# A change to a kernel

A Trainium2 kernel in raw Bass for eight cores. Each change is traced through the code before it is run; then its result is given, and at the end why.

## The inputs

From the reference program:

~~~python
kernel_name = 'mk_prb_d1_jaxref_1024_4d715f'
def setup_inputs(seed: int = 0):
    np.random.seed(seed)
    _w = jnp.asarray
    def _L0_attn_setup():
        import jax, jax.numpy as jnp
        import numpy as np
        NUM_HEADS = 16
        EPS = 1e-05
        key = jax.random.key(seed)
        ks = jax.random.split(key, 9)
        B, S, D = (2, 2048, 1024)
        s = 1.0 / np.sqrt(D)
        return {'x': jax.random.normal(ks[0], (B, S, D), dtype=jnp.float32), 'Wq': jax.random.uniform(ks[1], (D, D), jnp.float32, -s, s), 'bq': jax.random.uniform(ks[2], (D,), jnp.float32, -s, s), 'Wk': jax.random.uniform(ks[3], (D, D), jnp.float32, -s, s), 'bk': jax.random.uniform(ks[4], (D,), jnp.float32, -s, s), 'Wv': jax.random.uniform(ks[5], (D, D), jnp.float32, -s, s), 'bv': jax.random.uniform(ks[6], (D,), jnp.float32, -s, s), 'Wo': jax.random.uniform(ks[7], (D, D), jnp.float32, -s, s), 'bo': jax.random.uniform(ks[8], (D,), jnp.float32, -s, s)}
    _L0_attn_in = _L0_attn_setup()
    def _L0_ffn_setup():
        import jax, jax.numpy as jnp
        import numpy as np
        LN_EPS = 1e-12
        key = jax.random.key(seed)
        ks = jax.random.split(key, 8)
        B, S, H, I, E = (4, 2048, 1024, 4096, 8)
        sH = 1.0 / np.sqrt(H)
        sI = 1.0 / np.sqrt(I)
        return {'hidden_states': jax.random.normal(ks[0], (B, S, H), dtype=jnp.float32), 'Wr': jax.random.uniform(ks[1], (E, H), jnp.float32, -sH, sH), 'W1': jax.random.uniform(ks[2], (E, H, I), jnp.float32, -sH, sH), 'b1': jax.random.uniform(ks[3], (E, I), jnp.float32, -sH, sH), 'Wo': jax.random.uniform(ks[4], (I, H), jnp.float32, -sI, sI), 'bo': jax.random.uniform(ks[5], (H,), jnp.float32, -sI, sI), 'gamma': jnp.ones((H,), jnp.float32), 'beta': jnp.zeros((H,), jnp.float32)}
    _L0_ffn_in = _L0_ffn_setup()
    _d = {
        "L0_attn_x": _L0_attn_in["x"],
        "L0_attn_Wq": _L0_attn_in["Wq"],
        "L0_attn_bq": _L0_attn_in["bq"],
        "L0_attn_Wk": _L0_attn_in["Wk"],
        "L0_attn_bk": _L0_attn_in["bk"],
        "L0_attn_Wv": _L0_attn_in["Wv"],
        "L0_attn_bv": _L0_attn_in["bv"],
        "L0_attn_Wo": _L0_attn_in["Wo"],
        "L0_attn_bo": _L0_attn_in["bo"],
        "L0_ffn_Wr": _L0_ffn_in["Wr"],
        "L0_ffn_W1": _L0_ffn_in["W1"],
        "L0_ffn_b1": _L0_ffn_in["b1"],
        "L0_ffn_Wo": _L0_ffn_in["Wo"],
        "L0_ffn_bo": _L0_ffn_in["bo"],
        "L0_ffn_gamma": _L0_ffn_in["gamma"],
        "L0_ffn_beta": _L0_ffn_in["beta"],
    }
    _x0 = _d["L0_attn_x"]
    _d["L0_attn_x"] = jax.random.normal(jax.random.fold_in(jax.random.key(seed), 1), (4, 4096, 1024), dtype=_x0.dtype)
    del _x0
    return _d
~~~

## The kernel

This version passes the check below. Parts that the changes do not touch are left out, as marked.

~~~python
import numpy as np
import ml_dtypes
from contextlib import ExitStack
import concourse.bass as bass
import concourse.mybir as mybir
from concourse.bass_utils import run_bass_kernel_spmd
F32 = mybir.dt.float32
BF16 = mybir.dt.bfloat16
I32 = mybir.dt.int32
AF = mybir.ActivationFunctionType
ALU = mybir.AluOpType
AX = mybir.AxisListType.X
# ... lines 13 to 17 left out
NP = 8
CAPS = [296, 288, 284, 272, 264, 260, 256, 256]
BASE = [sum(CAPS[:r]) for r in range(NE + 1)]
NSLOT = BASE[NE]
NBLK = NSLOT // 128
NPASS = 8
XA = [(0, 296, 584)[r % 3] for r in range(NE)]
XR = 868
HR = 768
EPS1 = 1e-5
EPS3 = 1e-12
def groups_first():
    out = []
    for k in range(3):
        out.append([("Q", k), ("K", k), ("K", 4 + k), ("V", k), ("NQ", k), ("NK", k),
                    ("V", 4 + k), ("NK", 4 + k)])
# ... lines 34 to 39 stand in the diff
    out += [("NK", i) for i in range(4, 8)] + [("V", 6), ("V", 7)]
    if g == 1:
        out.append(("RT", 0))
    return out
def n_units(kind):
    return 8 if kind in ("Q", "K", "V") else 1
def base_of(g):
    return 32 * g + (1 if g >= 2 else 0)
def index_of(g):
    seq = [x for blk in groups_first() for x in blk] if g == 0 else groups_fill(g)
    return {key: base_of(g) + i for i, key in enumerate(seq)}
# ... lines 51 to 57 stand in the diff
    for i in range(0, len(seq), 2):
        two = tuple(seq[i:i + 2])
        kind = two[0][0]
        for part in range(n_parts(kind)):
            for phase in range(2):
                runs += [(two, part, phase, u) for u in range(n_steps(kind))]
        runs.append(None)
    def spread(rate):
        plan, at, credit = [[] for _ in range(128)], 0, 0.0
        for n in range(124):
            credit = min(credit + rate, 3.0)
            if at < len(runs) and runs[at] is None:
                at += 1
                continue
            while at < len(runs) and runs[at] and credit >= 1 and len(plan[n]) < 2:
                if plan[n] and plan[n][-1][:3] != runs[at][:3]:
                    break
                plan[n].append(runs[at])
                at += 1
                credit -= 1
        return plan, at >= len(runs) - 1
    rate = 1.0
    while not spread(rate)[1]:
        rate += 0.01
    return spread(rate)[0]
def build():
    nc = bass.Bass("TRN2", target_bir_lowering=False)
    x_h = nc.dram_tensor("xseq", [S, D], F32, kind="ExternalInput").ap()
    wq_h = nc.dram_tensor("wq_c", [NP, 128, 1024], F32, kind="ExternalInput").ap()
    wk_h = nc.dram_tensor("wk_c", [NP, 128, 1024], F32, kind="ExternalInput").ap()
# ... lines 88 to 121 left out
    with ctx:
# ... lines 123 to 125 left out
        constf = sb(ctx, "constf", 161, F32)
# ... lines 127 to 133 left out
        four = constf[:, 145:153]
# ... lines 135 to 142 left out
        bn = [part(12) for j in range(2)]
# ... lines 144 to 151 left out
        bnx = part(12)
# ... lines 153 to 159 left out
        mk = part(1)
        msw = part(1)
        msi = sb(ctx, "msi", 1, I32)
# ... lines 163 to 168 stand in the diff
        idxg = sb(ctx, "idxg", NBLK, I32)
        idxs = sb(ctx, "idxs", NBLK, I32)
        st_x = ExitStack()
# ... lines 172 to 175 left out
        O_u = sb(st_a, "O_u", 16 * 1024, BF16)
        wo = sb(st_a, "wo", 8 * 1024, BF16)
# ... lines 178 to 239 left out
        V = [None, None]
        KT[0] = sb(st_b, "KT0", S, BF16)
        QT[0] = sb(st_b, "QT0", T, BF16)
        V[0] = sb(st_b, "V0", 32 * 192, BF16)
# ... lines 244 to 248 left out
        V[1] = sb(st_c, "V1", 32 * 192, BF16)
# ... lines 250 to 253 left out
        xnb = [sb(st_c, f"xnb{j}", D, BF16) for j in range(2)]
        xt = [sb(st_c, f"xt{j}", D, F32) for j in range(6)]
        st_c.close()
# ... lines 257 to 266 stand in the diff
        hT = sb(st_b, "hT", 32 * HR, BF16)
        bo2s = sb(st_b, "bo2s", D, F32)
        w1r += [sb(st_b, f"w1r{j}", 2048, BF16) for j in range(4, 8)]
# ... lines 270 to 277 left out
        fb = [ps(pa, f"fb{j}", 512, F32) for j in range(2)]
# ... lines 279 to 289 left out
        def sem(name):
            return E(nc.semaphore(name))
# ... lines 292 to 294 left out
        s_bos = sem("s_bos")
# ... lines 296 to 312 left out
        s_F = sem("s_F")
        s_E = sem("s_E")
# ... lines 315 to 318 left out
        s_P = sem("s_P")
# ... lines 320 to 323 left out
        s_O = sem("s_O")
# ... lines 325 to 333 left out
        s_wo = sem("s_wo")
# ... lines 335 to 337 left out
        s_op = sem("s_op")
        s_ob = sem("s_ob")
        s_rl = sem("s_rl")
        s_os = sem("s_os")
# ... lines 342 to 347 stand in the diff
        f_lp = sem("f_lp")
        f_ix = sem("f_ix")
        f_g = [sem(f"f_g{j}") for j in range(3)]
# ... lines 351 to 366 left out
        f_all = [f_li, f_lp, f_ix, *f_g, f_T, f_X, *f_w, f_Z, f_G, f_Y, f_Ye, f_x, f_xa, f_be, *f_rb, *f_xg,
                 f_vs, f_sq, f_o, *f_sc]
# ... lines 369 to 380 stand in the diff
                    out_se[f] = n_se
                else:
# ... lines 383 to 389 stand in the diff
                    if (part, phase, u) == (n_parts(two[0][0]) - 1, 1, n_steps(two[0][0]) - 1):
                        at.setdefault(n, []).extend(two)
            done_at.append(at)
# ... lines 393 to 410 left out
        def pe_times():
            at, now = {("T", b): 0.0 for b in range(3)}, 0.0
            for e in range(NE):
                outs = [(b, oc) for b in blocks_of_step(e) for oc in range(32)]
                for ic in range(32):
                    now += CAPS[e] / 300
                    at["Z", e * 32 + ic] = now
                    if ic % 8 == 4 and ic // 8 >= 1 and ic // 8 - 1 < len(loads_of_step(e)):
# ... lines 419 to 428 left out
        def pool_order():
# ... lines 430 to 437 left out
            return [what for _, what in sorted(todo, key=lambda x: x[0])]
# ... lines 439 to 444 left out
        def _(sy):
            for i in range(32):
                row = (i // 2) * 128 + (T if i % 2 else 0)
                if i >= 6:
                    sy.wait_ge(s_np if i % 2 else s_nm, i // 2 - 2)
                sy.dma_start(out=xt[i % 6][:, :], in_=x_h[row:row + 128, :]).then_inc(s_xl[i % 6], 16)
            sy.wait_ge(s_to, 16)
            sy.dma_start(out=iota, in_=iota_c[:, :]).then_inc(s_io, 16)
            sy.wait_ge(s_F, n_groups)
            sy.dma_start(out=bos[:, :], in_=bo_h[:, :]).then_inc(s_bos, 16)
            sy.wait_ge(s_wo2c, 16 * 16)
            for c in range(16):
# ... lines 457 to 469 stand in the diff
            if b >= 3:
                ge.wait_ge(f_T, b - 2)
# ... lines 472 to 496 left out
                out=w1r[k % 8][:, :], out_offset=None, in_=w1bf[:, :],
                in_offset=bass.IndirectOffsetOnAxis(widx[:, k:k + 1], 0)).then_inc(f_w[k % 8], 16)
# ... lines 499 to 506 stand in the diff
                    gp_gather_xe(ge, i)
                elif what == "X":
                    gp_gather_x(ge, i)
                elif what == "SC":
# ... lines 511 to 514 left out
        def _(ge):
# ... lines 516 to 520 left out
            ge.memset(V[0][:, :].rearrange("p (c s) -> p c s", s=192)[:, :, 64:128], 1.0).then_inc(s_ms, 1)
# ... lines 522 to 525 left out
            for t in range(16):
# ... lines 527 to 530 left out
                ge.tensor_scalar(out=xnb[j][:, :], in0=xt[(2 * t + 1) % 6][:, :], scalar1=rsp[j][:, 1:2],
                                 scalar2=nmp[j][:, 1:2], op0=ALU.mult, op1=ALU.add).then_inc(s_np, 1)
# ... lines 533 to 535 left out
            ge.wait_ge(s_np, 16)
            ge.memset(V[1][:, :].rearrange("p (c s) -> p c s", s=192)[:, :, 64:128], 1.0).then_inc(s_ms, 1)
            def cast_w1(k):
# ... lines 539 to 556 stand in the diff
                        ge.dma_start(out=wo[:, lo:lo + 2048], in_=wo_h[:, lo:lo + 2048]).then_inc(s_wo, 16)
            ge.wait_ge(s_ix, 1)
            for r in range(NE):
# ... lines 560 to 565 stand in the diff
                ge.wait_ge(s_xns[j], 16 * 8)
            ge.wait_ge(s_O, 32)
            for j in range(4):
# ... lines 569 to 578 stand in the diff
            with ge.If(n > 1):
                with ge.Fori(1, n) as _p:
                    for j in range(3):
# ... lines 582 to 591 left out
                    ge.wait_ge(f_ix, 1)
# ... lines 593 to 607 left out
        def te_hidden(te, e, ic):
            z = e * 32 + ic
            k = z // 2
            if ic == 0:
                te.wait_ge(f_X, -(-BASE[e + 1] // 128))
            if ic % 2 == 0:
# ... lines 614 to 616 left out
            for kc in range(8):
                lo = kc * XR + XA[e]
                ins = te.matmul(zp[z % 2][:, 0:CAPS[e]],
                                w1r[k % 8][:, kc * 256 + (ic % 2) * 128:kc * 256 + (ic % 2 + 1) * 128],
                                xeT[:, lo:lo + CAPS[e]],
                                start=(kc == 0), stop=(kc == 7))
            ins.then_inc(f_Z, 1)
        def te_out(te, b, ic):
            if ic == 0:
# ... lines 626 to 628 left out
            lo = ic * HR + (b * 128) % HR
            for hb in range(2):
                ins = te.matmul(yp[b % 2][:, hb * 512:(hb + 1) * 512], hT[:, lo:lo + 128],
                                wo2[:, ic * 1024 + hb * 512:ic * 1024 + (hb + 1) * 512],
                                start=(ic == 0), stop=(ic == 31))
            if ic == 31:
                ins.then_inc(f_Y, 1)
# ... lines 636 to 642 stand in the diff
                    te_hidden(te, e, ic)
                    if ic % 8 == 4 and ic // 8 >= 1 and ic // 8 - 1 < len(ins_b):
                        te_block_in(te, ins_b[ic // 8 - 1])
                    for b, oc in outs[ic * len(outs) // 32:(ic + 1) * len(outs) // 32]:
# ... lines 647 to 652 left out
            for hb in range(2):
                for ic in range(32):
                    lo = ic * HR + (b * 128) % HR
                    ins = te.matmul(yp[b % 2][:, hb * 512:(hb + 1) * 512], hT[:, lo:lo + 128],
                                    wo2[:, ic * 1024 + hb * 512:ic * 1024 + (hb + 1) * 512],
                                    start=(ic == 0), stop=(ic == 31))
                ins.then_inc(f_Y, 1)
        @block.tensor
        def _(te):
            def unit(key, u):
                kind, i = key
                f = idx[0][key]
                bank = fb[f % 2]
                w = wqkv[0]
                if u == 0 and f >= 2:
                    if f - 2 in out_ve:
                        te.wait_ge(s_E, out_ve[f - 2])
                    else:
                        te.wait_ge(s_E0, out_se[f - 2])
                if kind in ("Q", "K"):
                    off = 0 if kind == "Q" else 1024
                    ins = te.matmul(bank[:, :], w[:, off + u * 128:off + (u + 1) * 128],
                                    xnT[:, u * S + i * 512:u * S + (i + 1) * 512],
                                    start=(u == 0), stop=(u == 7))
                elif kind == "V":
                    j = u // 2
                    for kc in range((u % 2) * 4, (u % 2) * 4 + 4):
                        tok = (4 * i + j) * 128
                        ins = te.matmul(bank[:, j * 128:(j + 1) * 128],
# ... lines 682 to 684 left out
                else:
                    te.wait_ge(s_sqr, squares_upto(0, key))
                    sl = square_slot(0, key)
                    ins = te.matmul(bank[:, :], bones[:, :], sqq[:, sl * 512:(sl + 1) * 512],
                                    start=True, stop=True)
                if u == n_units(kind) - 1:
                    ins.then_inc(s_F, 1)
            halves = [0]
            def step(g, two, part, phase, u):
                kind = two[0][0]
                last = u == n_steps(kind) - 1
                w = wqkv[g % 2]
                if u == 0:
                    if phase == 0 and part == 0:
                        te.wait_ge(s_E, out_ve[idx[g][two[0]] - 1])
                        if kind in ("NQ", "NK"):
# ... lines 701 to 706 stand in the diff
                    for b, (_, i) in enumerate(two):
                        r0 = 64 * ((b + phase + part) % 2)
                        r1 = r0 + 64
                        if kind in ("Q", "K"):
                            off = (0 if kind == "Q" else 1024) + u * 128
                            ins = te.matmul(fb[b][:, :], w[r0:r1, off:off + 128],
                                            xnT[r0:r1, u * S + i * 512:u * S + (i + 1) * 512],
                                            start=(phase == 0 and u == 0), stop=(phase == 1 and last))
                        elif kind == "V":
                            tok = (4 * i + part) * 128
                            ins = te.matmul(fb[b][:, part * 128:(part + 1) * 128],
# ... lines 718 to 723 stand in the diff
                                            start=(phase == 0), stop=(phase == 1))
                        else:
                            sl = square_slot(g, (kind, i))
                            ins = te.matmul(fb[b][:, :], bones[r0:r1, :], sqq[r0:r1, sl * 512:(sl + 1) * 512],
                                            start=(phase == 0), stop=(phase == 1))
                        if last and phase == 1 and part == n_parts(kind) - 1 and (kind != "V" or k == 7):
                            ins.then_inc(s_F, 1)
                if last and phase == 0:
# ... lines 732 to 734 left out
            first = groups_first()
# ... lines 736 to 792 left out
            def copied(f):
                if f > seen[0]:
                    if f in out_ve:
                        te.wait_ge(s_E, out_ve[f])
# ... lines 797 to 799 left out
            def scores(n):
                g, r = divmod(n, 128)
                qt, c = divmod(r, 32)
                copied(idx[g][("Q", qt)])
                copied(idx[g][("K", c // 4)])
                if n >= 2:
                    te.wait_ge(s_P, n - 1)
# ... lines 807 to 812 left out
            def values(n, rows, h, x):
                c = n % 32
                lo = rows * 64
                first = rows == 0 if h == x else rows == 1
                return te.matmul(acc[h][:, :],
                                 V[(n // 128) % 2][lo:lo + 64, c * 192 + h * 64:c * 192 + h * 64 + 128],
                                 P[n % 6][lo:lo + 64, h * 512:(h + 1) * 512],
                                 start=(c == 0 and first), stop=(c == 31 and not first))
# ... lines 821 to 827 stand in the diff
                                        oneR[h * 64:h * 64 + 64, tt * 128:(tt + 1) * 128],
                                        oneB[h * 64:h * 64 + 64, tt * 3 * NBLK:(tt + 1) * 3 * NBLK],
                                        start=(tt == 0), stop=(tt == 15))
                if k == 3:
                    ins.then_inc(s_lp, 1)
# ... lines 833 to 836 left out
            for key in first[3][6:]:
                project(key)
            for p in range(513):
                n = 2 * p
# ... lines 841 to 847 stand in the diff
                if n + 2 < 1024:
                    te.wait_ge(s_P, n + 1)
                    scores(n + 2)
                if fresh:
                    for two, part, phase, u in plan[0]:
                        step(g + 1, two, part, phase, u)
                    te.wait_ge(s_P, n + 2)
                    scores(n + 3)
                    for two, part, phase, u in plan[1]:
                        step(g + 1, two, part, phase, u)
                    te.wait_ge(s_cp, a // 32)
                if a >= 0:
                    te.wait_ge(s_P, a + 2)
                    copied(idx[a // 128][("V", (a % 32) // 4)])
# ... lines 862 to 867 left out
                if not fresh:
                    for two, part, phase, u in plan[0]:
                        step(g + 1, two, part, phase, u)
                    if n + 3 < 1024:
                        te.wait_ge(s_P, n + 2)
# ... lines 873 to 877 left out
                    values(a + 1, 0, 1 - x, x)
                    values(a + 1, 1, x, x).then_inc(s_V, 1)
# ... lines 880 to 894 stand in the diff
                    for hb in range(2):
                        ins = te.matmul(yp[tt % 2][:, hb * 512:(hb + 1) * 512],
                                        O_u[:, tt * 1024 + g * 128:tt * 1024 + (g + 1) * 128],
                                        wo[:, g * 1024 + hb * 512:g * 1024 + (hb + 1) * 512],
                                        start=(g == 0), stop=(g == 7))
                ins.then_inc(s_op, 1)
# ... lines 901 to 917 left out
        def se_block_in(se, b):
# ... lines 919 to 922 left out
            lo = XA[e] + 128 * b - BASE[e]
# ... lines 924 to 926 left out
            se.activation(out=view[:, :, lo:lo + n], in_=src[:, :, 0:n], func=AF.Copy).then_inc(f_X, 1)
        def se_gelu(se, e, ic):
            z = e * 32 + ic
            se.wait_ge(f_Z, z + 1)
            lo, cap = BASE[e] % HR, CAPS[e]
            n = min(cap, HR - lo)
            bias = b1s[:, e * 32 + ic:e * 32 + ic + 1]
            if n < cap:
                se.activation(out=hT[:, ic * HR:ic * HR + cap - n], in_=zp[z % 2][:, n:cap],
                              func=AF.Gelu, bias=bias)
            se.activation(out=hT[:, ic * HR + lo:ic * HR + lo + n], in_=zp[z % 2][:, 0:n],
                          func=AF.Gelu, bias=bias).then_inc(f_G, 1)
        def se_ffn(se, first):
            for e in range(NE):
                ins_b = loads_of_step(e)
# ... lines 942 to 951 stand in the diff
            for k in range(3):
                j = (NBLK - 3 + k) % 2
# ... lines 954 to 957 left out
        def _(se):
            for dst, src in [(constf, cf_c), (constb, cb_c)]:
# ... lines 960 to 963 left out
            first = groups_first()
            def project(key):
                kind, i = key
                if kind not in ("Q", "K"):
                    return
                f = idx[0][key]
                dst, bias = (QT[0], bqs[:, 0:1]) if kind == "Q" else (KT[0], bks[:, 0:1])
                slot = 0 if kind == "Q" else 1 if i < 4 else 2
                se.wait_ge(s_F, f + 1)
                if i % 4 >= 1:
                    se.wait_ge(s_F, idx[0][{0: ("NQ", i - 1), 1: ("NK", i - 1), 2: ("NK", i - 1)}[slot]] + 1)
                se.activation(out=sqq[:, slot * 512:(slot + 1) * 512], in_=fb[f % 2][:, :],
                              func=AF.Square, bias=bias).then_inc(s_sqr, 1)
                se.activation(out=dst[:, i * 512:(i + 1) * 512], in_=fb[f % 2][:, :],
                              func=AF.Identity, bias=bias).then_inc(s_E0, 1)
            for i in range(20):
# ... lines 980 to 987 left out
                if i >= 8:
                    k, j = divmod(i - 8, 4)
                    for key in first[k][2 * j:2 * j + 2]:
# ... lines 991 to 1008 left out
            for key in first[3]:
                project(key)
            se.wait_ge(s_np, 16)
            for n in range(1024):
# ... lines 1013 to 1016 left out
                    se.wait_ge(s_V, n // 2 - 2)
                se.wait_ge(s_S, n + 1)
# ... lines 1019 to 1035 stand in the diff
                    se_block_in(se, tt - 11)
            o_apply(15)
            n = se.value_load(npi[0:1, 0:1])
# ... lines 1039 to 1045 left out
        def ve_onehot(ve, link, R, B):
# ... lines 1047 to 1053 left out
            ve.tensor_scalar(out=b4[:, :, 1, :], in0=b4[:, :, 0, :], scalar1=rowid, scalar2=None, op0=ALU.mult)
            return ve.tensor_tensor(out=b4[:, :, 2, :], in0=b4[:, :, 0, :],
                                    in1=iota[:, 0:16].unsqueeze(2).to_broadcast([128, 16, NBLK]), op=ALU.mult)
        def ve_lists(ve, link, total, tok, out):
            link(ve.scalar_tensor_tensor(out=tok[:, :], in0=total[:, 2 * NBLK:3 * NBLK], scalar=128.0,
                                         in1=total[:, NBLK:2 * NBLK], op0=ALU.mult, op1=ALU.add))
            link(ve.scalar_tensor_tensor(out=out[:, :], in0=total[:, 0:NBLK], scalar=-float(T), in1=tok[:, :],
                                         op0=ALU.mult, op1=ALU.add))
            link(ve.tensor_scalar(out=idxs[:, :], in0=out[:, :], scalar1=float(T), scalar2=None, op0=ALU.add))
            ve.tensor_copy(out=idxg[:, :], in_=tok[:, :]).then_inc(f_ix, 1)
        def ve_rsqrt(ve, link, out, var):
            link(ve.tensor_scalar(out=out[:, :].bitcast(I32), in0=var[:, :].bitcast(I32),
# ... lines 1066 to 1072 left out
        def ve_x(ve, link, b):
# ... lines 1074 to 1084 left out
            ve.scalar_tensor_tensor(out=xb[b % 3][:, :], in0=xg[j][:, :], scalar=rsx[j][:, :], in1=bo2s[:, :],
                                    op0=ALU.mult, op1=ALU.add).then_inc(f_x, 1)
            ve.wait_ge(f_rb[j], 16 * (b // 2 + 1))
            ve.tensor_tensor(out=rb[j][:, :], in0=rb[j][:, :], in1=xg[j][:, :], op=ALU.add).then_inc(f_xa, 1)
            ve.wait_ge(f_xa, b + 1)
            ve.tensor_tensor(out=rb[j][:, :], in0=rb[j][:, :], in1=bes[:, :], op=ALU.add).then_inc(f_be, 1)
        def ve_ffn(ve, link):
            ve_x(ve, link, 0)
            for b in range(NBLK):
                j = b % 2
                row = xb[b % 3]
                last = b == NBLK - 1
# ... lines 1097 to 1099 left out
                for h in range(2):
                    lo = h * 512
                    if last or h == 0:
                        ve.wait_ge(f_Y, b + 1 + (h if last else 0))
# ... lines 1104 to 1108 left out
                        ve.wait_ge(f_Ye, b + 1 + (h if last else 0))
# ... lines 1110 to 1115 left out
                else:
                    link(ins)
                    link(ve.tensor_scalar(out=sd[j][:, :], in0=mv[j][:, 1:2], scalar1=EPS3, scalar2=None,
                                          op0=ALU.add))
                    ve_rsqrt(ve, link, rs[j], sd[j])
                link(ve.scalar_tensor_tensor(out=row[:, :], in0=row[:, :], scalar=mv[j][:, 0:1],
                                             in1=gas[:, :], op0=ALU.subtract, op1=ALU.mult))
# ... lines 1123 to 1126 left out
                ve.scalar_tensor_tensor(out=row[:, :], in0=row[:, :], scalar=rs[j][:, :],
                                        in1=rb[j][:, :], op0=ALU.mult, op1=ALU.add).then_inc(f_o, 1)
        @block.vector
        def _(ve):
            chain = [0]
            def link(ins):
                ins.then_inc(s_d, 1)
                chain[0] += 1
                ve.wait_ge(s_d, chain[0])
            def copy_out(g, key):
                kind, i = key
                f = idx[g][key]
                bank = fb[(f - base_of(g)) % 2]
                ve.wait_ge(s_F, f + 1)
                if kind == "Q":
                    ve.tensor_scalar(out=QT[g % 2][:, i * 512:(i + 1) * 512], in0=bank[:, :],
                                     scalar1=bqs[:, g:g + 1], scalar2=None, op0=ALU.add).then_inc(s_E, 1)
                elif kind == "K":
                    ve.tensor_scalar(out=KT[g % 2][:, i * 512:(i + 1) * 512], in0=bank[:, :],
                                     scalar1=bks[:, g:g + 1], scalar2=None, op0=ALU.add).then_inc(s_E, 1)
                elif kind == "V":
                    ve.tensor_copy(
# ... lines 1149 to 1154 stand in the diff
                    col = i if kind == "NQ" else 4 + i
                    ve.reduce_max(out=mx[:, col:col + 1], in_=bank[:, :], axis=AX).then_inc(s_E, 1)
            def square(src, lo, hi, slot):
                ve.tensor_tensor(out=sqq[:, slot * 512:slot * 512 + hi - lo], in0=src[:, lo:hi],
                                 in1=src[:, lo:hi], op=ALU.mult).then_inc(s_sqr, 1)
            def bound(g):
                f = max(idx[g][("NK", 7)], idx[g][("NQ", 3)])
                ve.wait_ge(s_E, out_ve[f])
                ve.reduce_max(out=mq[:, :], in_=mx[:, 0:4], axis=AX)
                link(ve.reduce_max(out=mk[:, :], in_=mx[:, 4:12], axis=AX))
                link(ve.tensor_tensor(out=mq[:, :], in0=mq[:, :], in1=mk[:, :], op=ALU.mult))
# ... lines 1166 to 1168 left out
                link(ve.tensor_scalar(out=msi[:, :], in0=mq[:, :].bitcast(I32), scalar1=0.5,
                                      scalar2=532487669.0, op0=ALU.mult, op1=ALU.add))
                if g >= 2:
                    ve.wait_ge(s_P, 128 * (g - 1))
                ve.tensor_scalar(out=negm[g % 2][:, :], in0=msi[:, :].bitcast(F32), scalar1=-0.13125,
                                 scalar2=None, op0=ALU.mult).then_inc(s_ng, 1)
            ve.memset(epsA[:, :], EPS1)
            ve.memset(epsC[:, :], EPS3)
            first = groups_first()
            def prologue(key):
                if key[0] not in ("Q", "K"):
                    copy_out(0, key)
            for i in range(19):
                t = i - 1
                if 0 <= t < 16:
# ... lines 1184 to 1190 left out
                    ve.scalar_tensor_tensor(out=nmp[j][:, :], in0=mean, scalar=-1.0, in1=rsp[j][:, :],
                                            op0=ALU.mult, op1=ALU.mult).then_inc(s_nr, 1)
# ... lines 1193 to 1255 left out
            def slots(step):
                if step == 0:
                    ve.wait_ge(s_E, out_ve[idx[1][("RT", 0)]])
# ... lines 1259 to 1320 left out
                else:
# ... lines 1322 to 1324 left out
                    link(ve.scalar_tensor_tensor(out=srow[:, :], in0=sblk[:, :], scalar=-128.0,
                                                 in1=dsel[:, :], op0=ALU.mult, op1=ALU.add))
                    ve.sem_inc(s_dst, 1)
            def drain(q):
                ve.wait_ge(s_V, 16 * (q + 1))
                if q >= 1:
                    ve.wait_ge(s_O, q)
                ve.tensor_copy(out=stAB[:, :], in_=accAB[:, :]).then_inc(s_cp, 1)
            def divide(q, step):
                g, qt = divmod(q, 4)
                if step == 0:
                    ve.wait_ge(s_cp, q + 1)
                    ve.tensor_copy(out=sums[0:64, :], in_=stA[64:128, :])
                    link(ve.tensor_copy(out=sums[64:128, :], in_=stB[0:64, :]))
                elif step <= 4:
                    lo = (step - 1) * 128
                    link(ve.reciprocal(out=rec[:, lo:lo + 128], in_=sums[:, lo:lo + 128]))
                elif step == 5:
                    ve.tensor_tensor(out=stA[0:64, :], in0=stA[0:64, :], in1=rec[0:64, :], op=ALU.mult)
                    link(ve.tensor_tensor(out=stB[64:128, :], in0=stB[64:128, :], in1=rec[64:128, :],
                                          op=ALU.mult))
                else:
                    view = O_u[:, :].rearrange("p (t g c) -> p t g c", g=8, c=128)
                    ve.tensor_scalar(out=view[0:64, 4 * qt:4 * qt + 4, g, :],
                                     in0=stA[0:64, :].rearrange("p (t c) -> p t c", c=128),
                                     scalar1=bvs[0:64, g:g + 1], scalar2=None, op0=ALU.add)
                    ve.tensor_scalar(out=view[64:128, 4 * qt:4 * qt + 4, g, :],
# ... lines 1352 to 1357 stand in the diff
                ve.wait_ge(s_xns[j], 16 * 8)
            ve.wait_ge(s_nm, 16)
            ve.wait_ge(s_np, 16)
# ... lines 1361 to 1366 left out
            for n in range(1024):
# ... lines 1368 to 1372 left out
                if q >= 1 and c in steps_at:
                    divide(q - 1, steps_at[c])
                if n in slots_at:
                    slots(slots_at[n])
# ... lines 1377 to 1389 stand in the diff
                        if key == ("K", 7):
                            ve.wait_ge(s_E, out_ve[f])
                            square(QT[(g + 1) % 2], 0, 2048, 0)
                        if key == ("NQ", 3):
                            square(KT[(g + 1) % 2], 0, 2048, 0)
                        if key == ("NK", 3):
# ... lines 1396 to 1434 stand in the diff
                with ve.Fori(1, n) as _p:
                    meet(ve)
# ... lines 1437 to 1506 left out
~~~

## The check

Each version is built for the chip and then run in the instruction-level simulator with its race detector on. The run must end, and the outputs must be finite and agree with the reference within bounds. A version can fail by a data race, a semaphore race, a deadlock, NaN or inf, wrong values, a read of memory that it has not written, or a refusal by the build. The simulator fills memory that was never written with NaN and refuses most reads of bytes that still belong to an earlier tile. The race detector takes semaphore waits and drains, with what follows from them, as order. Queue order serves between TensorE's matmuls and transposes, except in the row-tile case below; on another engine it does not order a compute instruction's write after an earlier compute instruction's read, whatever the distance. It also counts as data races, when nothing orders them, two engines on one PSUM bank and 32-partition quadrant, reads included; two matmuls from different row tiles of one tiling mode into one bank and quadrant; and two Pool instructions in which different Q7 cores both read or both write the same 16 partitions, the cores being counted from each operand's start partition. A wait on an engine's compute instruction covers its earlier compute instructions. Most reads of SBUF or PSUM bytes last written under another tensor's name are refused, padding included.

## Change 1, to the kernel above

~~~diff
--- before.py
+++ after.py
@@ -34,6 +34,8 @@
     out.append([("Q", 3), ("K", 3), ("K", 7), ("NQ", 3), ("NK", 3), ("NK", 7), ("V", 3), ("V", 7)])
     return out
 def groups_fill(g):
+    if g == NP:
+        return [("O", i) for i in range(16)]
     out = [("Q", i) for i in range(4)] + [("K", i) for i in range(8)]
     out += [("V", 0), ("V", 1)] + [("NQ", i) for i in range(4)] + [("V", 2), ("V", 3)]
     out += [("NK", i) for i in range(4)] + [("V", 4), ("V", 5)]
@@ -51,7 +53,15 @@
 def n_parts(kind):
     return {"V": 4, "RT": 2}.get(kind, 1)
 def n_steps(kind):
-    return {"Q": 8, "K": 8, "V": 2}.get(kind, 1)
+    return {"Q": 8, "K": 8, "V": 2, "O": 8}.get(kind, 1)
+def output_plan():
+    plan = [[] for _ in range(128)]
+    for tt in range(8):
+        two = (("O", 2 * tt), ("O", 2 * tt + 1))
+        for phase in range(2):
+            for u in range(8):
+                plan[55 + 9 * tt + 4 * phase + u // 2].append((two, 0, phase, u))
+    return plan
 def fill_plan(g):
     seq = groups_fill(g + 1)
     runs = []
@@ -163,6 +173,8 @@
         negm = [part(1) for j in range(2)]
         srow = part(16)
         sblk = part(16)
+        mv8, rs8, nm8 = constf[:, 128:144], constf[:, 145:153], constf[:, 153:161]
+        va4, ta4, tb4 = bnx[:, 0:4], bnx[:, 4:8], bnx[:, 8:12]
         npi = sb(ctx, "npi", 1, I32)
         widx = sb(ctx, "widx", NE * 16, I32)
         bidx = sb(ctx, "bidx", NE, I32)
@@ -257,10 +269,10 @@
         st_b.close()
         st_b = ExitStack()
         rt = [None] * 16
-        for j in range(7, 16):
+        for j in (0, 1, 2, 3, 4, 5, 6, 7, 13):
             rt[j] = sb(st_b, f"rt{j}", D, F32)
         bos = sb(st_b, "bos", D, F32)
-        for j in (5, 6, 4, 0, 1, 2, 3):
+        for j in (14, 15, 12, 8, 9, 10, 11):
             rt[j] = sb(st_b, f"rt{j}", D, F32)
         st_b.close()
         st_b = ExitStack()
@@ -342,6 +354,8 @@
         s_osq = sem("s_osq")
         s_or = sem("s_or")
         s_oa = sem("s_oa")
+        s_or8 = sem("s_or8")
+        s_pa = sem("s_pa")
         s_rs = [sem(f"s_rs{j}") for j in range(3)]
         s_gb = sem("s_gb")
         f_li = sem("f_li")
@@ -369,12 +383,12 @@
         b_in = sem("b_in")
         b_go = sem("b_go")
         b_out = sem("b_out")
-        idx = [index_of(g) for g in range(NP)]
-        plans = [fill_plan(g) for g in range(NP - 1)]
+        idx = [index_of(g) for g in range(NP + 1)]
+        plans = [fill_plan(g) for g in range(NP - 1)] + [output_plan()]
         n_groups = base_of(NP)
         pos_last = {g: max(idx[g].values()) for g in range(NP)}
         out_ve, out_se, n_ve, n_se = {}, {}, 0, 0
-        for g in range(NP):
+        for g in range(NP + 1):
             for key, f in sorted(idx[g].items(), key=lambda kv: kv[1]):
                 if g == 0 and key[0] in ("Q", "K"):
                     n_se += 1
@@ -383,7 +397,7 @@
                     n_ve += 1
                     out_ve[f] = n_ve
         done_at = []
-        for g in range(NP - 1):
+        for g in range(NP):
             at = {}
             for n in range(128):
                 for two, part, phase, u in plans[g][n]:
@@ -457,13 +471,16 @@
                 sy.wait_ge(s_P, 128 * (NP - 1) + 6 * c + 1)
                 sy.dma_start(out=wo2[:, c * 2048:(c + 1) * 2048], in_=wo2bf[c]).then_inc(s_wo2, 16)
             for tt in range(16):
-                sy.wait_ge(s_oa, tt + 1)
-                grp = 0 if tt < 5 else 1 if tt < 12 else 2
+                if tt < 8:
+                    sy.wait_ge(s_pa, tt + 1)
+                else:
+                    sy.wait_ge(s_oa, tt - 7)
+                grp = 0 if 8 <= tt < 12 else 1 if tt <= 12 else 2
                 sy.dma_start(out=res_scr[tt * 128:(tt + 1) * 128, :], in_=rt[tt][:, :]).then_inc(s_rs[grp], 16)
-                if tt == 8:
-                    sy.wait_ge(s_rs[0], 16 * 5)
+                if tt == 14:
+                    sy.wait_ge(s_rs[1], 16 * 9)
                     sy.dma_start(out=bo2s[:, :], in_=bo2_h[:, :]).then_inc(s_gb, 16)
-            sy.wait_ge(s_op, 16)
+            sy.wait_ge(s_op, 8)
             sy.dma_start(out=gas[:, :], in_=ga_h[:, :]).then_inc(s_gb, 16)
             sy.dma_start(out=bes[:, :], in_=be_h[:, :]).then_inc(s_gb, 16)
         def gp_gather_xe(ge, b):
@@ -499,8 +516,9 @@
         def gp_ffn(ge, first):
             for what, i in pool_order():
                 if first and (what, i) == ("X", 0):
-                    ge.wait_ge(s_rs[1], 16 * 7)
-                    ge.wait_ge(s_rs[2], 16 * 4)
+                    ge.wait_ge(s_rs[0], 16 * 4)
+                    ge.wait_ge(s_rs[1], 16 * 9)
+                    ge.wait_ge(s_rs[2], 16 * 3)
                 if what == "W":
                     gp_weights(ge, i)
                 elif what == "XE":
@@ -539,18 +557,23 @@
                 if k >= 4:
                     ge.wait_ge(s_w1c[k % 4], 16 * (k // 4))
                 ge.dma_start(out=w1bf[k * 128:(k + 1) * 128, :], in_=w1_h[k]).then_inc(s_w1c[k % 4], 16)
-            for g in range(NP):
+            def apply_rows(tt):
+                ge.tensor_scalar(out=rt[tt][:, :], in0=rt[tt][:, :], scalar1=rs8[:, tt:tt + 1],
+                                 scalar2=nm8[:, tt:tt + 1], op0=ALU.mult, op1=ALU.add).then_inc(s_pa, 1)
+            for g in range(NP - 1):
                 if g + 2 < NP:
                     ge.wait_ge(s_F, pos_last[g] + 1)
                     load_w(g + 2)
-                for c in range(18):
-                    ge.wait_ge(s_P, 128 * g + 7 * c + 1)
-                    i = 18 * g + c
+                for c in range(21):
+                    i = 21 * g + c
+                    if i >= 144:
+                        break
+                    ge.wait_ge(s_P, 128 * g + 6 * c + 1)
                     if i < 96 and i % 6 == 5:
                         ge.dma_start(out=wo2bf[i // 6], in_=wo2_h[i // 6]).then_inc(s_wo2c, 16)
                     else:
                         cast_w1(i - min((i + 1) // 6, 16))
-                    if g == 2 and c % 4 == 3:
+                    if g == 2 and c % 4 == 3 and c < 16:
                         if c == 3:
                             ge.wait_ge(s_rt, 16)
                         lo = 2048 * (c // 4)
@@ -560,6 +583,9 @@
                 ge.indirect_dma_start(
                     out=b1s[:, r * 32:(r + 1) * 32], out_offset=None, in_=b1_h[:, :],
                     in_offset=bass.IndirectOffsetOnAxis(bidx[:, r:r + 1], 0)).then_inc(s_b1, 16)
+            ge.wait_ge(s_or8, 1)
+            for tt in range(4):
+                apply_rows(tt)
             ge.wait_ge(f_ix, 1)
             n = ge.value_load(npi[0:1, 0:1])
             for j in range(2):
@@ -569,10 +595,13 @@
                 ge.wait_ge(s_w1c[j], 16 * 32)
             for k in range(4):
                 gp_weights(ge, k)
-            ge.wait_ge(s_op, 4)
+            ge.wait_ge(s_F, base_of(NP + 1))
             for b in range(3):
                 gp_gather_xe(ge, b)
-            ge.wait_ge(s_rs[0], 16 * 5)
+            ge.wait_ge(s_or8, 2)
+            for tt in range(4, 8):
+                apply_rows(tt)
+            ge.wait_ge(s_rs[0], 16 * 4)
             for k in range(4, 8):
                 gp_weights(ge, k)
             gp_ffn(ge, True)
@@ -636,7 +665,7 @@
         def te_ffn(te, first):
             for e in range(NE):
                 if first and e == 1:
-                    te.wait_ge(s_ob, 16)
+                    te.wait_ge(s_ob, 8)
                 outs = [(b, ic) for b in blocks_of_step(e) for ic in range(32)]
                 ins_b = loads_of_step(e)
                 for ic in range(32):
@@ -701,6 +730,10 @@
                             te.wait_ge(s_sqr, squares_upto(g, two[-1]))
                         if kind == "RT":
                             te.wait_ge(s_oh, 1)
+                        if kind == "O":
+                            te.wait_ge(s_wo, 16 * 4)
+                            te.wait_ge(f_ix, 1)
+                            te.wait_ge(s_O, 29 + two[0][1] // 8)
                     elif phase == 1:
                         te.wait_ge(s_H, halves[0])
                 for k in range(u * 4, u * 4 + 4) if kind == "V" else range(1):
@@ -718,6 +751,11 @@
                                             xnT[r0:r1, k * S + tok:k * S + tok + 128],
                                             w[r0:r1, 2048 + k * 128:2048 + (k + 1) * 128],
                                             start=(phase == 0 and k == 0), stop=(phase == 1 and k == 7))
+                        elif kind == "O":
+                            ins = te.matmul(fb[b][:, :],
+                                            O_u[r0:r1, (i // 2) * 1024 + u * 128:(i // 2) * 1024 + (u + 1) * 128],
+                                            wo[r0:r1, u * 1024 + (i % 2) * 512:u * 1024 + (i % 2 + 1) * 512],
+                                            start=(phase == 0 and u == 0), stop=(phase == 1 and last))
                         elif kind == "RT":
                             m = ones if part else up
                             ins = te.matmul(fb[b][:, part * 128:(part + 1) * 128], m[r0:r1, :], oh[r0:r1, :],
@@ -821,7 +859,7 @@
             def lists(k):
                 if k == 0:
                     te.wait_ge(s_li, 1)
-                    te.wait_ge(s_E, n_ve)
+                    te.wait_ge(s_E, out_ve[n_groups - 1])
                 for tt in range(4 * k, 4 * k + 4):
                     for h in range(2):
                         ins = te.matmul(fb[h][:, 0:3 * NBLK],
@@ -841,7 +879,7 @@
                 a = n - 2
                 g, r = divmod(n, 128)
                 x = (p + 1) % 2
-                plan = [plans[g][r], plans[g][r + 1]] if g < NP - 1 else [[], []]
+                plan = [plans[g][r], plans[g][r + 1]] if g < NP else [[], []]
                 if r == 0 and g < NP - 1:
                     te.wait_ge(s_w[(g + 1) % 2], 48 * ((g + 1) // 2 + 1))
                 fresh = a >= 0 and a % 32 == 0 and a > 0
@@ -880,15 +918,15 @@
                 if not fresh:
                     for two, part, phase, u in plan[1]:
                         step(g + 1, two, part, phase, u)
-                if g == NP - 1 and 40 <= r < 48:
-                    lists((r - 40) // 2)
+                if g == NP - 1 and 34 <= r < 42:
+                    lists((r - 34) // 2)
             te.wait_ge(s_wo, 16 * 4)
             te.wait_ge(s_E, n_ve)
             te.wait_ge(s_cp, 32)
-            for tt in range(16):
+            for tt in range(8, 16):
                 te.wait_ge(s_O, 29 + tt // 4)
-                if tt >= 2:
-                    te.wait_ge(s_ob, tt - 1)
+                if tt >= 10:
+                    te.wait_ge(s_ob, tt - 9)
                 else:
                     te.wait_ge(s_P, 1024)
                 for g in range(8):
@@ -942,10 +980,9 @@
                 for ic in range(32):
                     if first and e == 0 and ic == 0:
                         se.wait_ge(s_b1, 16 * NE)
-                        se.wait_ge(s_rs[0], 16 * 5)
-                        se.wait_ge(s_rs[1], 16 * 7)
-                    if first and e == 0 and ic == 13:
-                        se.wait_ge(s_rs[2], 16 * 4)
+                        se.wait_ge(s_rs[1], 16 * 9)
+                    if first and e == 0 and ic == 20:
+                        se.wait_ge(s_rs[2], 16 * 3)
                     se_gelu(se, e, ic)
                     if ic % 8 == 4 and ic // 8 >= 1 and ic // 8 - 1 < len(ins_b):
                         se_block_in(se, ins_b[ic // 8 - 1])
@@ -1019,17 +1056,17 @@
                 se.activation(out=P[n % 6][:, :], in_=sc[n % 2][:, :], func=AF.Exp,
                               bias=negm[g % 2][:, :], scale=0.125).then_inc(s_P, 1)
             def o_apply(tt):
-                se.wait_ge(s_or, tt + 1)
+                se.wait_ge(s_or, tt - 7)
                 se.activation(out=rt[tt][:, :], in_=rt[tt][:, :], func=AF.Identity,
                               bias=nmr[tt % 2][:, :], scale=rs[tt % 2][:, :]).then_inc(s_oa, 1)
-            for tt in range(17):
+            for tt in range(8, 17):
                 if tt < 16:
-                    se.wait_ge(s_ob, tt + 1)
+                    se.wait_ge(s_ob, tt - 7)
                     se.activation(out=rt[tt][:, :], in_=rt[tt][:, :], func=AF.Relu).then_inc(s_rl, 1)
-                if tt >= 2:
+                if tt >= 10:
                     o_apply(tt - 2)
-                if tt >= 1:
-                    se.wait_ge(s_os, tt)
+                if tt >= 9:
+                    se.wait_ge(s_os, tt - 8)
                     se.activation(out=sd[(tt - 1) % 2][:, :], in_=mv[(tt - 1) % 2][:, 1:2], func=AF.Sqrt,
                                   bias=epsA[:, :]).then_inc(s_osq, 1)
                 if 11 <= tt < 14:
@@ -1149,6 +1186,11 @@
                         out=V[g % 2][:, :].rearrange("p (c h d) -> p c h d", h=3, d=64)[
                             :, 4 * i:4 * i + 4, 0:3:2, :],
                         in_=bank[:, :].rearrange("p (c h d) -> p c h d", h=2, d=64)).then_inc(s_E, 1)
+                elif kind == "O":
+                    lo = (i % 2) * 512
+                    ve.wait_ge(s_bos, 16)
+                    ve.tensor_tensor(out=rt[i // 2][:, lo:lo + 512], in0=bank[:, :], in1=bos[:, lo:lo + 512],
+                                     op=ALU.add).then_inc(s_E, 1)
                 elif kind == "RT":
                     ve.tensor_copy(out=pc[:, :], in_=bank[:, 0:256]).then_inc(s_E, 1)
                 else:
@@ -1352,6 +1394,27 @@
                                      in0=stB[64:128, :].rearrange("p (t c) -> p t c", c=128),
                                      scalar1=bvs[64:128, g:g + 1], scalar2=None,
                                      op0=ALU.add).then_inc(s_O, 1)
+            def rows_early(tt):
+                ve.wait_ge(s_E, out_ve[idx[NP]["O", 2 * tt + 1]])
+                link(ve.tensor_scalar(out=rt[tt][:, :], in0=rt[tt][:, :], scalar1=0.0, scalar2=None, op0=ALU.max))
+                ve.bn_stats(out=bn[tt % 2][:, 0:6], in_=rt[tt][:, 0:512])
+                link(ve.bn_stats(out=bn[tt % 2][:, 6:12], in_=rt[tt][:, 512:1024]))
+                link(ve.bn_aggr(out=mv8[:, 2 * tt:2 * tt + 2],
+                                in_=bn[tt % 2][:, :].rearrange("p (c s) -> p c s", s=6)))
+            def roots_early(k):
+                m2 = mv8[:, 8 * k:8 * k + 8].rearrange("p (t s) -> p t s", s=2)
+                out = rs8[:, 4 * k:4 * k + 4]
+                link(ve.tensor_scalar(out=va4, in0=m2[:, :, 1], scalar1=EPS1, scalar2=None, op0=ALU.add))
+                link(ve.tensor_scalar(out=out.bitcast(I32), in0=va4.bitcast(I32),
+                                      scalar1=-0.5, scalar2=1597463007.0, op0=ALU.mult, op1=ALU.add))
+                for _ in range(3):
+                    link(ve.tensor_tensor(out=ta4, in0=out, in1=out, op=ALU.mult))
+                    link(ve.tensor_tensor(out=ta4, in0=ta4, in1=va4, op=ALU.mult))
+                    link(ve.tensor_scalar(out=tb4, in0=ta4, scalar1=-0.5, scalar2=1.5,
+                                          op0=ALU.mult, op1=ALU.add))
+                    link(ve.tensor_tensor(out=out, in0=out, in1=tb4, op=ALU.mult))
+                ve.scalar_tensor_tensor(out=nm8[:, 4 * k:4 * k + 4], in0=m2[:, :, 0], scalar=-1.0, in1=out,
+                                        op0=ALU.mult, op1=ALU.mult).then_inc(s_or8, 1)
             steps_at = {3: 0, 6: 1, 9: 2, 12: 3, 15: 4, 18: 5, 20: 6}
             slots_at = {128 + 32 * (s // 4) + 23 + 2 * (s % 4): s for s in range(18)}
             for j in range(2):
@@ -1377,13 +1440,13 @@
                 if g == NP - 1 and r == 22:
                     ve.wait_ge(s_io, 16)
                     ve_onehot(ve, link, oneR, oneB).then_inc(s_li, 1)
-                if g == NP - 1 and r == 56:
+                if g == NP - 1 and r == 46:
                     ve.wait_ge(s_lp, 1)
                     link(ve.tensor_copy(out=lsum[:, :], in_=fb[0][:, 0:3 * NBLK]))
                     link(ve.tensor_tensor(out=lsum[:, :], in0=lsum[:, :], in1=fb[1][:, 0:3 * NBLK],
                                           op=ALU.add))
                     ve_lists(ve, link, lsum, ltok, lout)
-                if g < NP - 1:
+                if g < NP:
                     for key in done_at[g].get(r, []):
                         copy_out(g + 1, key)
                         f = idx[g + 1][key]
@@ -1396,39 +1459,46 @@
                             square(KT[(g + 1) % 2], 2048, 4096, 0)
                         if key == ("NK", 7):
                             bound(g + 1)
+                        if key[0] == "O" and key[1] % 2 == 1 and key[1] < 15:
+                            rows_early(key[1] // 2)
+                        if key == ("O", 7):
+                            roots_early(0)
             drain(31)
             def o_add(tt):
-                ve.wait_ge(s_op, tt + 1)
+                ve.wait_ge(s_op, tt - 7)
                 ve.tensor_tensor(out=rt[tt][:, :], in0=yp[tt % 2][:, :], in1=bos[:, :],
                                  op=ALU.add).then_inc(s_ob, 1)
             def o_scale(tt):
-                ve.wait_ge(s_osq, tt + 1)
-                if tt >= 2:
-                    ve.wait_ge(s_oa, tt - 1)
+                ve.wait_ge(s_osq, tt - 7)
+                if tt >= 10:
+                    ve.wait_ge(s_oa, tt - 9)
                 link(ve.reciprocal(out=rs[tt % 2][:, :], in_=sd[tt % 2][:, :]))
                 ve.scalar_tensor_tensor(out=nmr[tt % 2][:, :], in0=mv[tt % 2][:, 0:1], scalar=-1.0,
                                         in1=rs[tt % 2][:, :], op0=ALU.mult, op1=ALU.mult).then_inc(s_or, 1)
-            for step in range(5):
+            for step in range(3):
                 divide(31, step)
             ve.wait_ge(s_bos, 16)
-            for tt in range(17):
-                if tt < 16:
+            o_add(8)
+            for step in range(3, 7):
+                divide(31, step)
+            for tt in range(8, 17):
+                if 8 < tt < 16:
                     o_add(tt)
-                if tt == 0:
-                    divide(31, 5)
-                    divide(31, 6)
-                if tt >= 2:
+                if tt == 9:
+                    rows_early(7)
+                    roots_early(1)
+                if tt >= 10:
                     o_scale(tt - 2)
-                if tt >= 1:
+                if tt >= 9:
                     t = tt - 1
-                    ve.wait_ge(s_rl, t + 1)
+                    ve.wait_ge(s_rl, t - 7)
                     ve.bn_stats(out=bn[t % 2][:, 0:6], in_=rt[t][:, 0:512])
                     link(ve.bn_stats(out=bn[t % 2][:, 6:12], in_=rt[t][:, 512:1024]))
                     ve.bn_aggr(out=mv[t % 2][:, :],
                                in_=bn[t % 2][:, :].rearrange("p (c s) -> p c s", s=6)).then_inc(s_os, 1)
             o_scale(15)
             ve.wait_ge(s_gb, 48)
-            ve.wait_ge(s_oa, 16)
+            ve.wait_ge(s_oa, 8)
             n = ve.value_load(npi[0:1, 0:1])
             ve_ffn(ve, link)
             with ve.If(n > 1):
~~~

### Trace

1. The hunks in order.
- `groups_fill(8)` returns 16 "O" keys. `n_steps("O")` is 8. `output_plan` fills entries 55 to 125.
- `mv8`, `rs8`, `nm8` alias `constf[:, 128:161]`, and `va4`, `ta4`, `tb4` alias `bnx`.
- The `rt` slots are reordered. `s_or8` and `s_pa` are new.
- `idx` gains entry 8, `plans` gains `output_plan()`, and `out_ve` and `done_at` run one group further.
- SP stores rows 0-7 on `s_pa` and rows 8-15 on `s_oa`, with new `s_rs` groups. `s_op` ends at 8.
- Pool packs its casts as 21 per g, gains `apply_rows`, and now waits `s_F >= base_of(NP + 1)` where it waited `s_op >= 4`.
- TensorE gets an "O" step into `fb[0]` and `fb[1]`, an earlier `lists`, and a tail of rows 8-15.
- ScalarE handles rows 8-15 only.
- VectorE gets the "O" `copy_out`, `rows_early`, `roots_early`, and rebased counts.

2. Group numbering. `base_of(8)` is 32*8+1 = 257, so "O" i has f = 257+i, from 257 to 272. `copy_out` takes `fb[(f - base_of(g)) % 2]` = `fb[i % 2]`. The step writes `fb[b]`, where pair member b is "O" 2tt+b. The banks agree. `out_ve[n_groups - 1]` = `out_ve[256]` is the last copy of g = 7, which is what `lists(0)` needs.

3. The plan. For tt = 0, phase 0 sits at r = 55..58 and phase 1 at 59..62. For tt = 3 the range is 82..89, and for tt = 7 it is 118..125, below 128. Every entry holds two steps. At p = 512, n = 1024 gives g = 8, and `if g < NP` yields empty lists, so `plans[8]` is not read.

4. Does the first "O" step overwrite the lists in `fb`? `lists` runs at r = 34..40 on even r; VectorE reads both banks at r = 46 and then runs `ve_lists`, which ends in `then_inc(f_ix, 1)`. The "O" step waits `f_ix, 1`, so the `fb` reads are finished. Within a pair, member 0 uses rows 0-63 into `fb[0]` and member 1 uses rows 64-127 into `fb[1]`. Phase 1 swaps the rows and waits `s_H`. Two row tiles never share a bank unordered.

5. Are the `O_u` operands ready? The wait is `s_O >= 29 + two[0][1] // 8`: 29 for tt 0-3 and 30 for tt 4-7. `divide(28, 6)` is at q = 29, c = 20, which is r = 52 of g = 7, before r = 55. `divide(29, 6)` is at r = 84, before r = 91. VectorE's copies at r = 62 and later need only PE work from that r or earlier. No cycle closes there. `wo` is loaded at g = 2 with c = 3, 7, 11, 15, four loads, matching `s_wo, 16 * 4`.

6. The `rt` overlay. Each slot is 4096 bytes. Slots 0-8 hold rows 0-7 and 13, slot 9 holds `bos`, slots 10 and 11 hold rows 14 and 15, slot 12 holds row 12, and slots 13-16 hold rows 8-11. `hT` takes 32*768*2 = 49152 bytes, which is slots 0-11. `bo2s` is slot 12 and `w1r[4..7]` are slots 13-16. `s_rs[1]` counts rows 0-7 and 12, nine stores, and guards `bo2s`. `s_rs[0]` counts rows 8-11, four stores, and guards `w1r`. `s_rs[2]` counts 13-15. `hT` chunk ic = 21 begins at byte 32256 and reaches row 13 at 32768, while the wait stands at ic = 20. These close.

7. Early writes to `rt[0..7]` land on the old group-0 buffers and on bytes the left-out allocations decide. `copy_out` waits `s_F, f + 1` on an "O" matmul at r >= 62 of g = 7, after TensorE's g = 6 reads. TensorE matmuls complete in program order by the Trainium skill's tensor engine page, and the check's wait covers earlier instructions. Both halves of a row are written under the name `rt` before `rows_early` reads it.

8. The aliased constants. `four` is `constf[:, 145:153]`, and `slots` ends at n = 128+32*4+23+2 = 281, long before `roots_early(0)` at n = 985. The uses of columns 128-144 are left out, so nothing is concluded there. The operands are SBUF elementwise ones with `[P, 1]` scalars for Pool.

9. Pool's casts. i = 21g + c runs 0..143 with a break at 144. At i = 143 the cast index is 143-16 = 127, so there are 128 casts and 16 `wo2bf` transfers. The last wait is `s_P >= 128*6 + 6*17 + 1` = 871, which is reachable.

10. Pool after the casts: `ge.wait_ge(s_or8, 1)`, met by `roots_early(0)` at r = 89, then `apply_rows(0..3)` bring `s_pa` to 4. Next come weights, then
`ge.wait_ge(s_F, base_of(NP + 1))`.
`base_of(9)` = 32*9 + 1 = 289. How far does `s_F` go? `groups_first` has 3*8+8 = 32 keys, one increment each at the last `unit`. `groups_fill` gives 4+8+2+4+2+4+2+4+2 = 32, and 33 at g = 1. Through g = 7 that totals 32+33+6*32 = 257, which is also `n_groups`.

11. The "O" increments. The line is `if last and phase == 1 and part == n_parts(kind) - 1 and (kind != "V" or k == 7): ins.then_inc(s_F, 1)`. For "O", `n_parts` is 1, the k loop has one trip, and `last` means u = 7. Each key increments once, 16 in all. The final value is 257+16 = 273.

12. Could something else raise `s_F` by 16? Each `copy_out` waits `s_F, f + 1` as an exact group count, so extra increments would break these waits; `lists` signals `s_lp`, the tail `s_op`, and the FFN `f_Z` and `f_Y`. `base_of` is not touched by the diff and assumes 32 groups per g, while group 8 has 16. So 273 < 289 holds for ever.

13. Consequence. Pool stops before `gp_gather_xe(ge, 0)` and before `apply_rows(4..7)`. SP stops at tt = 4 on `s_pa >= 5`, so rows 4-15 are never stored and `s_rs[1]` stays at most 64. ScalarE waits at `s_rs[1], 16 * 9`. VectorE waits at `s_gb, 48`, because `bo2s` is queued behind row 14. TensorE gets no blocks. Every engine stands still.

14. The remaining tail. VectorE's `o_add(8)` waits `s_op, 1`. TensorE's tt = 8 needs `s_O >= 31`, set by `divide(30, 6)` at q = 31, c = 20, before the tail. tt = 12 needs 32, from `divide(31, 6)`, which comes before `o_add(9)`. `te.wait_ge(s_E, n_ve)` now includes the "O" copies, all done by r = 125. `s_oa` ends at 8. This tail is consistent.

15. Weighing. No printed line shows an earlier race or refusal; the hidden `constf` columns leave a little doubt. The wait for 289 on a semaphore that ends at 273 is certain on every schedule. The forecast is that Pool hangs at `s_F >= 289` and the run never ends.

Verdict before the run: it deadlocks (chance of passing: 3 in 100).

### Result

The version deadlocked.

~~~text
DeadlockException: Deadlock detected!
simulate(): machine quiescent with 5 timeline(s) still parked — deadlock:
  The program has branches, so an instruction said to be still to come may never run.
  Core 0: PL is stuck at I-752 (EventSemaphore, just before kernel.py:489): s_F (Sem128) is 273 and must be >= 289. Everything found on this core that adds to it has run; PE I-18006 (Matmult, kernel.py:755) is the last in program order.
  Core 0: ACT is stuck at I-28443 (EventSemaphore, just before kernel.py:1065): s_ob (Sem157) is 3 and must be >= 4. DVE I-31754 (TensorTensor, kernel.py:1469) would add 1, but comes 1 instruction after I-31753, where DVE is stuck; 4 more instructions would add to it.
  Core 0: DVE is stuck at I-31753 (EventSemaphore, just before kernel.py:1469): s_op (Sem156) is 3 and must be >= 4. PE I-18110 (Matmult, kernel.py:934) would add 1, but comes 26 instructions after I-18084, where PE is stuck; 4 more instructions would add to it.
  Core 0: PE is stuck at I-18084 (EventSemaphore, just before kernel.py:634): f_g0 (Sem172) is 0 and must be >= 16. PL I-754 (DMACopy, kernel.py:489) would add 16, but comes 2 instructions after I-752, where PL is stuck; 11 more instructions would add to it.
  Core 0: SP is stuck at I-149 (EventSemaphore, just before kernel.py:479): s_pa (Sem164) is 4 and must be >= 5. PL I-760 (TensorScalarPtr, kernel.py:561) would add 1, but comes 8 instructions after I-752, where PL is stuck; 3 more instructions would add to it.
~~~

## Trying a fix

Steps 10 to 13 already found this. The message has Pool at `s_F` 273, needing 289: `base_of(NP + 1)` assumes 32 keys in group 8, which holds 16 "O" keys. PE then lacks `f_g0`, SP lacks `s_pa` 5, and DVE and ACT lack `s_op` and `s_ob` 4. The wait has to name the last "O" group.

~~~diff
--- before.py
+++ after.py
@@ -596,5 +596,5 @@
             for k in range(4):
                 gp_weights(ge, k)
-            ge.wait_ge(s_F, base_of(NP + 1))
+            ge.wait_ge(s_F, n_groups + len(idx[NP]))
             for b in range(3):
                 gp_gather_xe(ge, b)
~~~

The threshold becomes 257 + 16 = 273, the value the message shows reached. Pool can then gather blocks 0 to 2 and apply rows 4 to 7, which releases PE and SP. The new risk is in what first runs now: the gather buffers have unprinted placement, and this wait no longer covers the last attention steps as `s_op >= 4` did. The printed store counts of 4, 9 and 3 agree, so a pass is likely. Chance of passing: 77 in 100.

The patched version passed the check.

The pass confirms that a wait for 273 opens and that the steps hidden behind it complete without a reported race; the patched version was not run on a chip. The patch cures the fault and asks for no count beyond the last "O" increment: Pool still waits for the last "O" matmul, and the gathers stay ahead of the tail's end. Whether the gathers need to wait even that long depends on the placement of their buffers, which is in left-out lines. It gives up nothing of the change. The unprinted buffer placement drew no report.

## Why change 1 failed

A wait opens only if its threshold is no higher than the sum of the increments that can run. That rule comes from the wait's meaning and the tool's message. Before the change Pool waited `s_op >= 4` out of 16 tail increments, so no group formula was involved. A chip would hang too (not run): the Trainium skill's hang page names unsatisfiable waits as a cause.

The trace in hindsight. The forecast before the first run was right. Steps 10 to 12 decided it, and they hold.

Step 13 is false in two places. "VectorE waits at `s_gb, 48`": it is stuck earlier, on `s_op >= 4` in `o_add(11)`. "ScalarE waits at `s_rs[1], 16 * 9`": it is stuck on `s_ob >= 4`, at tt = 11. Its SP stop and "TensorE gets no blocks" agree with the message.

Step 1's "fills entries 55 to 125" is loose by seven: 63, 72, 81, 90, 99, 108 and 117 stay empty, so step 3's "Every entry holds two steps" is true of the filled entries only. Its "alias `constf[:, 128:161]`" is loose by one: column 144 is in none of `mv8`, `rs8` and `nm8`.

Steps 7 and 8 left overlay and constant questions to unprinted lines; the patched version's pass settles them for the simulator. Step 14 did not mention the PE block wait in left-out tail lines.

To carry over. When a wait's threshold comes from a formula, recount the increments of that semaphore that can really run. A numbering formula that assumes a fixed group size, as here, gives too high a count once a shorter group is added.
